# A change to a kernel

A Trainium2 kernel in raw Bass. Each change is traced through the code before it is run; then its result is given, and at the end why.

## The inputs

From the reference program:

~~~python
kernel_name = 'mk_macaron_d1_jaxref_r4_18c11b'
_drawn_inputs = setup_inputs
def setup_inputs(seed: int=0):
    np.random.seed(seed)
    _w = jnp.asarray
    def _L0_attn_setup():
        import jax, jax.numpy as jnp
        import numpy as np
        import math
        E, N, K, R = (256, 16, 4, 64)
        B, L = (2, 512)
        key = jax.random.key(seed)
        ks = jax.random.split(key, 8)
        gn = lambda k, sh, sc: jax.random.normal(k, sh, dtype=jnp.float32) * sc
        W_z = gn(ks[0], (E, E), E ** (-0.5))
        W_params = gn(ks[1], (R + 2 * N, E), E ** (-0.5))
        conv_w = gn(ks[2], (E, 1, K), 0.5)
        dt_std = R ** (-0.5) * 0.1
        W_dt = jax.random.uniform(ks[3], (E, R), jnp.float32, -dt_std, dt_std)
        b_dt = jnp.full((E,), math.log(math.expm1(0.001)), dtype=jnp.float32)
        A_log = jnp.tile(jnp.log(jnp.arange(1, N + 1, dtype=jnp.float32))[None, :], (E, 1))
        D = jnp.ones((E,), dtype=jnp.float32)
        W_out = gn(ks[4], (E, E), E ** (-0.5))
        x = jax.random.normal(ks[5], (B, L, E), dtype=jnp.float32)
        return dict(x=x, W_z=W_z, W_params=W_params, conv_w=conv_w, W_dt=W_dt, b_dt=b_dt, A_log=A_log, D=D, W_out=W_out)
    _L0_attn_in = _L0_attn_setup()
    def _L0_ffn_setup():
        import jax, jax.numpy as jnp
        import numpy as np
        DIM = 256
        HIDDEN = 768
        SCALE = 1.0 / 127.0
        def _dequant(w_int, dtype):
            return w_int.astype(dtype) * jnp.asarray(SCALE, dtype)
        key = jax.random.key(seed)
        k_x, k_g, k_u, k_d = jax.random.split(key, 4)
        x = jax.random.normal(k_x, (4, 512, DIM), dtype=jnp.float32)
        w_gate = jax.random.randint(k_g, (HIDDEN, DIM), -127, 128, dtype=jnp.int32)
        w_up = jax.random.randint(k_u, (HIDDEN, DIM), -127, 128, dtype=jnp.int32)
        w_down = jax.random.randint(k_d, (DIM, HIDDEN), -127, 128, dtype=jnp.int32)
        return {'x': x, 'w_gate': w_gate, 'w_up': w_up, 'w_down': w_down}
    _L0_ffn_in = _L0_ffn_setup()
    _d = {'L0_attn_x': _L0_attn_in['x'], 'L0_attn_W_z': _L0_attn_in['W_z'], 'L0_attn_W_params': _L0_attn_in['W_params'], 'L0_attn_conv_w': _L0_attn_in['conv_w'], 'L0_attn_W_dt': _L0_attn_in['W_dt'], 'L0_attn_b_dt': _L0_attn_in['b_dt'], 'L0_attn_A_log': _L0_attn_in['A_log'], 'L0_attn_D': _L0_attn_in['D'], 'L0_attn_W_out': _L0_attn_in['W_out'], 'L0_ffn_w_gate': _L0_ffn_in['w_gate'], 'L0_ffn_w_up': _L0_ffn_in['w_up'], 'L0_ffn_w_down': _L0_ffn_in['w_down']}
    _x0 = _d['L0_attn_x']
    _d['L0_attn_x'] = jax.random.normal(jax.random.fold_in(jax.random.key(seed), 1), (16, 1024, 256), dtype=_x0.dtype)
    del _x0
    return _d
def setup_inputs(seed=0):
    import zlib
    import numpy as np
    out = dict(_drawn_inputs(seed))
    spreads = {'L0_attn_b_dt': (-6.907255172729492, 0.6), 'L0_attn_D': (1.0, 0.6)}
    factors = {'L0_attn_W_z': 8.0,
     'L0_attn_W_params': 8.0,
     'L0_attn_conv_w': 8.0,
     'L0_attn_W_dt': 8.0,
     'L0_attn_A_log': 8.0,
     'L0_attn_W_out': 8.0}
    for name, (base, spread) in spreads.items():
        noise = np.random.default_rng([zlib.crc32(name.encode()), seed]).standard_normal(out[name].shape)
        drawn = base * np.exp(spread * noise) if base else spread * noise
        out[name] = jnp.asarray(drawn.astype(out[name].dtype))
    for name, factor in factors.items():
        out[name] = (out[name] * factor).astype(out[name].dtype)
    return out
~~~

## The kernel

This version passes the check below. Parts that the changes do not touch are left out, as marked.

~~~python
from contextlib import ExitStack
import numpy as np
import concourse.bass as bass
from concourse import mybir
ALU = mybir.AluOpType
ACT = mybir.ActivationFunctionType
AX_X = mybir.AxisListType.X
F32 = mybir.dt.float32
F32R = mybir.dt.float32r
F16 = mybir.dt.float16
I32 = mybir.dt.int32
P = 128
B, L, E = 16, 1024, 256
HID = 768
N, KW, R = 16, 4, 64
EH = E // P
CH = 512
NC = L // CH
TJ = CH // P
HM = HID // P
AHEAD, DECAYS = 2, 4
TERMS = 2
HIDS = 3
TANHS = 4
BANKS = 6
EPS = 1e-5
A_MIN = 1e-5
XS = 1024.0
Q = 127.0
GATE_HALF = 0.5 / (XS * Q)
H_SCALE = 0.25 / (XS * Q) ** 2
OUT_SCALE = 1.0 / Q
C_ROW, CD_ROW = 64, 96
PROWS = CD_ROW + N
LOOP_FROM, LOOP_TO = 2, 14
AT = {
    "gate": [0.87], "op": [3.88, 3.99, 4.08, 4.42], "ra": [3.44, 4.99, 5.66, 6.46], "dn1": [8.69, 8.72, 15.44, 15.85],
    "rs1": [8.8, 8.9, 16.04, 16.05], "dn2": [22.12, 22.8, 29.25, 31.79], "rs2": [22.88, 23.43, 32.25, 33.28],
    "ln3": [5.25, 9.94], "lr3": [5.75, 9.69], "lx3": [8.74, 12.06], "T3": [9.26, 14.82], "Te3": [9.38, 14.95],
    "Ts3": [11.21, 14.82], "Tl3": [11.26, 15.37], "ln2": [9.7, 16.14], "lr2": [9.64, 15.45], "lx2": [11.19, 17.3],
    "T2": [11.62, 17.93], "Te2": [14.99, 18.7], "ln1": [20.5, 27.62], "lr1": [20.62, 29.25], "lx1": [23.62, 32],
    "T1": [30, 33.76], "Te1": [28.38, 33.37], "Ts1": [30.2, 36.33], "Tl1": [29.38, 42.76], "pm": [18.57, 19.3],
    "pe": [19.2, 19.49], "pl": [20.37], "cv": [19.75, 21.88, 25.25, 26.62], "thcv": [20.44, 22.13, 25.18, 26.25],
    "us": [21.74, 22.69, 26.36, 27.07], "u0": [28.38], "dt": [20.75, 20.12, 24.07, 25.57], "da": [21.5, 20.5, 25.2, 26.07],
    "dl": [22.62, 22.88, 27.57, 27.57], "dp": [22.68, 23.62, 27.64, 28.95], "dt0": [31.18],
    "rm": [26.38, 27.89, 28.38, 30.38], "ai": [29.38, 28.45, 29.75, 34.84], "z": [4.56, 5.69, 4.56, 6.44],
    "thz": [5.68, 5.06, 4.31, 5.68], "zs": [6.56, 6.8, 5.56, 6.68], "gu1": [-2, 7], "gu2": [14, 21], "st": [30, 33.37],
    "ld": [12.51, 14.25], "d": [36.49, 38.99],
    "bc": [-0.1, 0.9, 1.15, 0.9, 1.15, 0.9, 0.9, 0.9, 1.02, 0.9, 0.9, 0.9, 1.52, 0.9, 0.9, 0.9], "cm": [1.4], "ex": [0.02],
}
PACE = {"gu1": 0.9, "gu2": 0.95}
LAGS = {"th": 0.23, "sh": 0.93, "hi": 1.94, "lo": 2.21}
def steps(b):
    ssm, ffn1, ffn2, ln1 = 0 <= b < B, 0 <= b + 1 < B, 0 <= b - 1 < B, 1 <= b + 2 < B
    out = []
    def put(name, i, *ev):
        out.append((AT[name][i], len(out), ev))
    def rows(f, bt):
        for c in range(NC):
            for kind in ("ln", "lr", "lx", "T", "Te") + (("Ts", "Tl") if f != 2 else ()):
                put(f"{kind}{f}", c, kind, f, bt, c)
    def hidden(f, bt):
        for c in range(NC):
            for m in range(HM):
                q = AT[f"gu{f}"][c] + m * PACE[f"gu{f}"]
                for lag, ev in ((0, ("gu",)), (LAGS["th"], ("th", "gu")), (LAGS["sh"], ("sh",)), (LAGS["hi"], ("hi",)),
                                (LAGS["lo"], ("lo",))):
                    out.append((q + lag, len(out), ev + (f, bt, c, m)))
    def down(f, bt):
        for c in range(NC):
            for jp in range(2):
                put(f"dn{f}", 2 * c + jp, "dn", f, bt, c, jp)
                put(f"rs{f}", 2 * c + jp, "rs", f, bt, c, jp)
    if ssm:
        for q in range(2 * N):
            out.append((q, -1, ("scan", b, q // EH, q % EH)))
            out.append((q + AT["cm"][0], len(out), ("cm", b, q // EH, q % EH)))
        for s in range(N):
            out.append((EH * s + AT["bc"][s], len(out), ("bc", b, s)))
        for h in range(EH):
            for c in range(NC):
                put("z", EH * h + c, "z", b, h, c)
                put("thz", EH * h + c, "th", "z", b, h, c)
                put("zs", EH * h + c, "zs", b, h, c)
    for q in range(2 * N):
        row, slot = (b, q + AHEAD) if q + AHEAD < 2 * N else (b + 1, q + AHEAD - 2 * N)
        if 0 <= row < B:
            out.append((q + AT["ex"][0], len(out), ("ex", row, slot // EH, slot % EH)))
    if ffn2:
        put("gate", 0, "gate", b - 1)
        for jp in range(2 * NC):
            put("op", jp, "op", b - 1, jp)
            put("ra", jp, "ra", b - 1, jp)
        rows(3, b - 1)
        hidden(2, b - 1)
        down(2, b - 1)
        for c in range(NC):
            put("st", c, "st", b - 1, c)
    if ffn1:
        hidden(1, b + 1)
        down(1, b + 1)
        rows(2, b + 1)
        for c in range(NC):
            put("pm", c, "pm", b + 1, c)
            put("pe", c, "pe", b + 1, c)
        put("pl", 0, "pl", b + 1)
        for h in range(EH):
            for c in range(NC):
                i = EH * h + c
                put("cv", i, "cv", b + 1, h, c)
                put("thcv", i, "th", "cv", b + 1, h, c)
                put("us", i, "us", b + 1, h, c)
                for kind in ("dt", "da", "dl", "dp", "rm", "ai"):
                    put(kind, i, kind, b + 1, h, c)
            put("d", h, "d", b + 1, h)
        put("u0", 0, "u0", b + 1)
        put("dt0", 0, "dt0", b + 1)
# ... lines 118 to 126 left out
class Counts:
    def __init__(self):
        self.at, self.bank, self.prev, self.total, self.was = {}, {}, {}, {}, {}
        last = {}
        self.slope = {}
        count, jobs, order = {}, 0, {}
        for b in range(-1, B + 1):
            for ev in steps(b):
                kind = ev[0]
                if kind == "T" and ev[1] != 2:
                    self.was[ev] = last.get(("gu", ev[3]))
                elif kind == "hi":
                    self.was[ev] = last.get("dn")
                elif kind == "lx":
                    self.was[ev] = last.get("T")
                if kind in ("lx", "T"):
                    assert last.get("row", "T") != kind, "rows are normalised and transposed in turns"
                    last["row"] = kind
                if kind == "gu":
                    last["gu", ev[3]] = ev + ("up",)
                elif kind == "dn":
                    last["dn"] = ev
                elif kind == "T":
                    last["T"] = ev + (EH - 1,)
                for job in self.jobs(ev):
# ... lines 152 to 163 left out
        one, two = self.total[LOOP_FROM - 1], self.total[LOOP_FROM + 1]
# ... lines 165 to 168 left out
    def jobs(ev):
        kind = ev[0]
        if kind == "gu":
            return [ev + ("gate",), ev + ("up",)]
        if kind == "T":
            return [ev + (h,) for h in range(EH)]
        return [ev] if kind in ("dn", "op", "z", "pm", "cv", "dt", "rm") else []
    @staticmethod
    def increments(ev):
        kind = ev[0]
# ... lines 179 to 181 left out
            return [("xhi", EH)] if ev[1] != 2 else []
        if kind == "cm":
            return [("weighted", 1), ("summed", 1)]
        one = {"bc": "c_spread", "gate": "gated", "pe": "c_high", "u0": "u_first", "dt0": "dt_first", "ai": "acc_begun",
               "d": "du", "da": "sp_exp", "dl": "sp_ln", "dp": "sp_sum", "th": "tanh", "hi": "hi",
               "lo": "lo", "lr": "rstd", "Ts": "lowered", "lx": "normed", "ex": "decay", "scan": "scanned"}
        if kind in one:
            return [(one[kind], {"gate": EH, "da": 2, "dp": 3, "dl": 3, "lr": 4, "Ts": EH}.get(kind, 1))]
        if kind in ("ld", "st"):
            return [(f"{kind}{ev[2]}", 16)]
        return []
def macaron_kernel(nc, x, W_z, W_params, conv_w, W_dt, b_dt, A_log, D, W_out, w_gate, w_up, w_down, out):
    K = Counts()
    with ExitStack() as ctx:
        def sb(name, shape, dt=F32):
            return ctx.enter_context(nc.sbuf_tensor(name, shape, dt))
        def sem(name):
            return ctx.enter_context(nc.semaphore(name))
# ... lines 200 to 212 left out
        hid_hi = sb("hid_hi", [P, HM, CH], F16)
        hid_lo = sb("hid_lo", [P, HM, CH], F16)
        zs = sb("zs", [P, EH, L])
        u = [sb(f"u{i}", [P, EH, 2 + L]) for i in range(2)]
        du = sb("du", [P, EH, L])
        dt = [sb(f"dt{i}", [P, EH, 1 + L]) for i in range(2)]
        params = sb("params", [P, L])
        c_parts = [sb(f"c_parts{i}", [P, L], F32R) for i in range(2)]
        ring = sb("ring", [P, DECAYS + 2 + TERMS, L])
        decay, g, cg = ring[:, 0:DECAYS, :], ring[:, DECAYS:DECAYS + 2, :], ring[:, DECAYS + 2:DECAYS + 2 + TERMS, :]
        acc = [sb(f"acc{i}", [P, EH, L]) for i in range(2)]
# ... lines 224 to 256 left out
        st_p, st_dt = flat[:, o:o + E], flat[:, o + E:o + E + EH * R]
        work = [ctx.enter_context(nc.psum_tensor(f"work{i}", [P, CH], F32)) for i in range(BANKS)]
        c_bank = ctx.enter_context(nc.psum_tensor("c_bank", [P, L], F32))
        ready = [sem(f"bank_ready{i}") for i in range(BANKS)]
        free = [sem(f"bank_free{i}") for i in range(BANKS)]
        S = {s: sem(s) for s in K.slope}
        w_landed, w_set, w_turned, w_kept = sem("w_landed"), sem("w_set"), sem("w_turned"), sem("w_kept")
        s_ident, s_exp, s_set, s_flag, s_fix = sem("s_ident"), sem("s_exp"), sem("s_set"), sem("s_flag"), sem("s_fix")
        def wait(eng, what, step, turn, less=0, apart=False):
            if (what, step) not in K.at:
                return
            s, n = K.at[what, step]
            n -= less
            if what in ("ready", "free"):
                s, slope = (ready if what == "ready" else free)[s], K.bank_slope
            else:
                s, slope = S[s], K.slope[s]
            if turn is not None:
                n = eng.to_reg(turn * slope + n) if apart else turn * slope + n
                if apart:
                    eng.wait_ge(s_set, 1)
            eng.wait_ge(s, n)
        def wait_before(eng, what, step, back, turn):
            before = K.prev[what, step]
            if len(before) >= back:
                wait(eng, what, before[-back], turn)
        def bank(job):
            return work[K.bank[job]]
        def done(job):
            return ready[K.bank[job]]
        def freed(job):
            return free[K.bank[job]]
        def parts(eng, part):
            for b in range(-1, LOOP_FROM):
                part(b, None)
            with eng.Fori(0, (LOOP_TO - LOOP_FROM) // 2) as turn:
                for b in (LOOP_FROM, LOOP_FROM + 1):
                    part(b, turn)
            for b in range(LOOP_TO, B + 1):
                part(b, None)
        def row(b, turn):
            return b if turn is None else turn * 2 + b
# ... lines 299 to 317 left out
            def part(b, turn):
                for ev in steps(b):
                    if ev[0] == "ld":
                        _, bt, c = ev
                        wait(sp, "free", ("dn", 1, bt - 1, c, 1), turn)
                        src = x[row(bt, turn)].rearrange("(c j p) e -> c p j e", c=NC, p=P)[c]
                        sp.dma_start(x_in[:, c * TJ:(c + 1) * TJ, :], src).then_inc(S[f"ld{c}"], 16)
                    elif ev[0] == "st":
                        _, bt, c = ev
                        wait(sp, "free", ("dn", 2, bt, c, 1), turn)
                        dst = out[row(bt, turn)].rearrange("(c j p) e -> c p j e", c=NC, p=P)[c]
                        sp.dma_start(dst, x_fin[:, c * TJ:(c + 1) * TJ, :]).then_inc(S[f"st{c}"], 16)
# ... lines 330 to 333 left out
        def _(pe):
# ... lines 335 to 337 left out
            def turn_group(blocks):
                nonlocal n
                if n >= BANKS:
                    pe.wait_ge(w_kept, n - BANKS + 1)
                for i, src in enumerate(blocks):
                    k, m = src.shape
                    last = pe.transpose(work[n % BANKS][0:m, i * P:i * P + k], src, ident[0:k, 0:k])
                last.then_inc(w_turned, 1)
                n += 1
# ... lines 347 to 362 left out
            def part(b, turn):
                def take(job):
                    s, n = K.at["free", job]
                    if n > 1:
                        n -= 1
                        pe.wait_ge(free[s], n if turn is None else turn * K.bank_slope + n)
                    return bank(job)
                for ev in steps(b):
# ... lines 371 to 401 left out
                    elif kind == "dn":
                        _, f, bt, c, jp = ev
                        wait(pe, "lo", ("lo", f, bt, c, HM - 1), turn)
                        dst = take(ev)
                        for j in range(2):
# ... lines 407 to 411 left out
                        last.then_inc(done(ev), 1)
                    elif kind == "op":
                        _, bt, jp = ev
                        wait(pe, "gated", ("gate", bt), turn)
                        dst = take(ev)
                        for j in range(2):
                            t = (2 * jp + j) * P
# ... lines 419 to 453 left out
                    elif kind == "rm":
                        _, bt, h, c = ev
                        wait(pe, "c_high", ("pe", bt, c), turn)
                        dst = take(ev)
                        pe.matmul(dst[:], inv_a_t[CD_ROW:CD_ROW + N, h * P:(h + 1) * P],
                                  params[CD_ROW:CD_ROW + N, c * CH:(c + 1) * CH],
                                  start=True, stop=True).then_inc(done(ev), 1)
                    elif kind == "bc":
                        _, bt, s = ev
                        wait(pe, "free", ("pm", bt, NC - 1), turn)
                        if s:
                            wait(pe, "weighted", ("cm", bt, s - 1, EH - 1), turn)
                        else:
                            wait(pe, "weighted", ("cm", bt - 1, N - 1, EH - 1), turn)
                        for c in range(NC):
                            last = pe.matmul(c_bank[:, c * CH:(c + 1) * CH], pick[C_ROW:P, s:s + 1].to_broadcast([P - C_ROW, P]),
                                             c_parts[bt % 2][C_ROW:P, c * CH:(c + 1) * CH], start=True, stop=True)
                        last.then_inc(S["c_spread"], 1)
            parts(pe, part)
        @block.scalar
        def _(act):
            act.wait_ge(w_landed, 16 * 11)
            nc.scalar.activation(a_coef[:], a_coef[:], ACT.Exp).then_inc(s_exp, 1)
            act.wait_ge(w_kept, groups)
            act.wait_ge(s_set, 1)
            def part(b, turn):
                for ev in steps(b):
# ... lines 481 to 521 left out
                    elif kind == "hi":
                        _, f, bt, c, m = ev
                        wait(act, "free", ("gu",) + ev[1:] + ("up",), turn)
                        if m == 0:
                            wait(act, "ready", K.was[ev], turn)
                        slot = K.at["hi", ev][1] % HIDS
                        nc.scalar.activation(hid_hi[:, m, :], hid[:, slot, :], ACT.Copy).then_inc(S["hi"], 1)
                    elif kind == "pe":
                        _, bt, c = ev
                        job = ("pm", bt, c)
                        wait(act, "ready", job, turn)
                        wait(act, "ready", ("rm", bt - 1, EH - 1, c), turn)
                        wait(act, "c_spread", ("bc", bt - 2, N - 1), turn)
                        src, t = bank(job), slice(c * CH, (c + 1) * CH)
                        nc.scalar.activation(params[0:R, t], src[0:R, :], ACT.Copy)
                        nc.scalar.activation(params[CD_ROW:CD_ROW + N, t], src[CD_ROW:CD_ROW + N, :], ACT.Copy)
                        nc.scalar.activation(c_parts[bt % 2][C_ROW:C_ROW + N, t], src[C_ROW:C_ROW + N, :], ACT.Copy)
                        nc.scalar.activation(c_parts[bt % 2][CD_ROW:CD_ROW + N, t], src[CD_ROW:CD_ROW + N, :],
                                             ACT.Copy).then_inc(S["c_high"], 1)
                    elif kind == "da":
                        _, bt, h, c = ev
                        job = ("dt",) + ev[1:]
                        wait(act, "ready", job, turn)
                        wait(act, "scanned", ("scan", bt - 2, N - 1, EH - 1), turn)
                        y = dt[bt % 2][:, h, 1 + c * CH:1 + (c + 1) * CH]
# ... lines 547 to 551 left out
                    elif kind == "dl":
                        _, bt, h, c = ev
                        wait(act, "sp_exp", ("da", bt, h, c), turn)
                        wait(act, "sp_sum", ("dp", bt, h - 1, c) if h else ("dp", bt - 1, EH - 1, c), turn)
                        nc.scalar.activation(sp_l[:, c, :], dt[bt % 2][:, h, 1 + c * CH:1 + (c + 1) * CH], ACT.Copy,
                                             bias=1.0).then_inc(S["sp_ln"], 1)
                        wait(act, "sp_ln", ev, turn, less=2)
                        nc.scalar.activation(sp_v[:, c, :], sp_l[:, c, :], ACT.Copy, bias=-1.0).then_inc(S["sp_ln"], 1)
                        wait(act, "sp_ln", ev, turn, less=1)
                        nc.scalar.activation(sp_l[:, c, :], sp_l[:, c, :], ACT.Ln).then_inc(S["sp_ln"], 1)
                    elif kind == "ex":
                        _, bt, s, h = ev
                        if s == 0 and h == 0:
                            wait(act, "dt_first", ("dt0", bt), turn)
                        before = K.prev["decay", ev]
                        if len(before) >= DECAYS:
                            wait(act, "scanned", ("scan",) + before[-DECAYS][1:], turn)
                        slot = K.at["decay", ev][1] % DECAYS
                        nc.scalar.activation(decay[:, slot, :], dt[bt % 2][:, h, 0:L], ACT.Exp,
                                             scale=a_coef[:, h, s:s + 1]).then_inc(S["decay"], 1)
            parts(act, part)
        @block.gpsimd
        def _(pool):
# ... lines 575 to 580 left out
            def part(b, turn):
                for ev in steps(b):
# ... lines 583 to 604 left out
                    elif kind == "dp":
                        _, bt, h, c = ev
                        y = dt[bt % 2][:, h, 1 + c * CH:1 + (c + 1) * CH]
                        wait(pool, "sp_ln", ("dl", bt, h, c), turn)
                        nc.gpsimd.tensor_tensor(sp_l[:, c, :], sp_l[:, c, :], sp_v[:, c, :],
                                                ALU.subtract).then_inc(S["sp_sum"], 1)
                        wait(pool, "sp_sum", ev, turn, less=2)
                        nc.gpsimd.tensor_tensor(y, sp_l[:, c, :], y, ALU.add).then_inc(S["sp_sum"], 1)
                        wait(pool, "sp_sum", ev, turn, less=1)
                        nc.gpsimd.tensor_tensor(y, sp_r[:, c, :], y, ALU.add).then_inc(S["sp_sum"], 1)
                    elif kind == "gate":
                        _, bt = ev
                        for h in range(EH):
                            wait(pool, "summed", ("cm", bt, N - 1, h), turn)
                            if h == 0:
                                wait(pool, "free", ("z", bt, EH - 1, NC - 1), turn)
                            nc.gpsimd.tensor_tensor(acc[bt % 2][:, h, :], acc[bt % 2][:, h, :], zs[:, h, :],
                                                    ALU.mult).then_inc(S["gated"], 1)
                    elif kind == "cm":
                        _, bt, s, h = ev
                        if s == 0 and h == 0:
                            wait(pool, "acc_begun", ("ai", bt, EH - 1, NC - 1), turn)
                        wait(pool, "weighted", ev, turn)
                        wait_before(pool, "summed", ev, 2, turn)
                        slot = K.at["weighted", ev][1] % TERMS
                        nc.gpsimd.tensor_tensor(acc[bt % 2][:, h, :], acc[bt % 2][:, h, :], cg[:, slot, :],
                                                ALU.add).then_inc(S["summed"], 1)
                    elif kind == "d":
                        _, bt, h = ev
                        if h == 0:
                            wait(pool, "u_first", ("u0", bt), turn)
                        wait(pool, "scanned", ("scan", bt - 1, N - 1, h), turn)
                        nc.gpsimd.tensor_tensor(du[:, h, :], u[bt % 2][:, h, 1:1 + L], u[bt % 2][:, h, 0:L],
                                                ALU.subtract).then_inc(S["du"], 1)
            parts(pool, part)
        @block.vector
        def _(dve):
            own = 0
            def then(ins):
                nonlocal own
                own += 1
                ins.then_inc(w_set, 1)
                dve.wait_ge(w_set, own)
# ... lines 648 to 676 left out
            def keep(copies):
                nonlocal n
                dve.wait_ge(w_turned, n + 1)
                for dst, src in copies(work[n % BANKS]):
                    last = nc.vector.tensor_copy(dst, src)
                last.then_inc(w_kept, 1)
                n += 1
# ... lines 684 to 704 left out
            def program(with_tiny):
                def part(b, turn):
                    for ev in steps(b):
# ... lines 708 to 749 left out
                        elif kind == "ra":
                            _, bt, jp = ev
                            job = ("op", bt, jp)
                            t = slice(2 * jp, 2 * jp + 2)
                            wait(dve, f"st{jp // 2}", ("st", bt - 1, jp // 2), turn)
                            wait(dve, "ready", job, turn)
                            nc.vector.tensor_tensor(
                                x_fin[:, t, :].rearrange("p j e -> p (j e)"), bank(job)[:],
                                x_mid[bt % 2][:, t, :].rearrange("p j e -> p (j e)"), ALU.add).then_inc(freed(job), 1)
                        elif kind == "zs":
                            _, bt, h, c = ev
                            job = ("z",) + ev[1:]
                            wait(dve, "tanh", ("th",) + job, turn)
                            wait(dve, "gated", ("gate", bt - 1), turn)
                            nc.vector.scalar_tensor_tensor(zs[:, h, c * CH:(c + 1) * CH], tanh[:, K.at["tanh", ("th",) + job][1] % TANHS, :], 1.0,
                                                           bank(job)[:], ALU.add, ALU.mult).then_inc(freed(job), 1)
                        elif kind == "pl":
                            _, bt = ev
                            for c in range(NC):
                                job = ("pm", bt, c)
                                wait(dve, "c_high", ("pe", bt, c), turn)
                                low = c_parts[bt % 2][CD_ROW:CD_ROW + N, c * CH:(c + 1) * CH]
                                nc.vector.tensor_tensor(low, bank(job)[CD_ROW:CD_ROW + N, :], low.bitcast(F32),
                                                        ALU.subtract).then_inc(freed(job), 1)
                        elif kind == "us":
                            _, bt, h, c = ev
                            job = ("cv",) + ev[1:]
                            wait(dve, "tanh", ("th",) + job, turn)
                            wait(dve, "du", ("d", bt - 2, EH - 1), turn)
                            nc.vector.scalar_tensor_tensor(u[bt % 2][:, h, 2 + c * CH:2 + (c + 1) * CH],
                                                           tanh[:, K.at["tanh", ("th",) + job][1] % TANHS, :], 1.0, bank(job)[:],
                                                           ALU.add, ALU.mult).then_inc(freed(job), 1)
                        elif kind == "u0":
                            _, bt = ev
                            wait(dve, "free", ("cv", bt, EH - 1, 0), turn)
                            nc.vector.tensor_copy(u[bt % 2][:, :, 1:2], u[bt % 2][:, :, 2:3]).then_inc(S["u_first"], 1)
# ... lines 786 to 788 left out
                            nc.vector.tensor_copy(dt[bt % 2][:, :, 0:1], dt[bt % 2][:, :, 1:2]).then_inc(S["dt_first"], 1)
                        elif kind == "ai":
# ... lines 791 to 793 left out
                            wait(dve, "ready", job, turn)
                            wait(dve, "u_first", ("u0", bt), turn)
                            nc.vector.tensor_tensor(t, bank(job)[:], u[bt % 2][:, h, 1 + c * CH:1 + (c + 1) * CH],
                                                    ALU.mult).then_inc(freed(job), 1)
                            wait(dve, "free", job, turn)
                            nc.vector.scalar_tensor_tensor(t, u[bt % 2][:, h, 2 + c * CH:2 + (c + 1) * CH], d_skip[:, h:h + 1], t,
                                                           ALU.mult, ALU.subtract).then_inc(S["acc_begun"], 1)
                        elif kind == "scan":
                            _, bt, s, h = ev
                            i, a = K.at["scanned", ev][1] % 2, K.at["decay", ("ex",) + ev[1:]][1] % DECAYS
                            if s == 0:
                                wait(dve, "du", ("d", bt, h), turn)
                            wait(dve, "decay", ("ex",) + ev[1:], turn)
                            was = K.prev["scanned", ev][-2:]
                            if len(was) == 2:
                                wait(dve, "weighted", ("cm",) + was[0][1:], turn)
                            scan = nc.vector.tensor_tensor_scan(g[:, i, :], du[:, h, :], decay[:, a, :], 0.0, ALU.add, ALU.mult)
                            if not with_tiny:
                                scan.then_inc(S["scanned"], 1)
                                continue
                            _, k = K.at["scanned", ev]
                            at = 4 * (k - 1) if turn is None else turn * (4 * K.slope["scanned"]) + 4 * (k - 1)
                            scan.then_inc(s_fix, 1)
                            before = K.prev["weighted", ("cm",) + ev[1:]][-TERMS:]
                            if len(before) == TERMS:
                                wait(dve, "summed", before[0], turn)
                            v = cg[:, K.at["weighted", ("cm",) + ev[1:]][1] % TERMS, :]
                            nc.vector.scalar_tensor_tensor(v, dt[bt % 2][:, h, 0:L], tiny[:, h, s:s + 1], u[bt % 2][:, h, 1:1 + L],
                                                           ALU.mult, ALU.mult).then_inc(s_fix, 1)
                            dve.wait_ge(s_fix, at + 2)
                            nc.vector.tensor_tensor_scan(v, decay[:, a, :], v, 0.0, ALU.mult, ALU.add).then_inc(s_fix, 1)
                            dve.wait_ge(s_fix, at + 3)
                            nc.vector.tensor_scalar(g[:, i, :], g[:, i, :], kept[:, h, s:s + 1], None, ALU.mult).then_inc(s_fix, 1)
                            dve.wait_ge(s_fix, at + 4)
                            nc.vector.tensor_tensor(g[:, i, :], g[:, i, :], v, ALU.add).then_inc(S["scanned"], 1)
                        elif kind == "cm":
                            _, bt, s, h = ev
                            i, k = K.at["weighted", ev][1] % 2, K.at["weighted", ev][1] % TERMS
                            wait(dve, "scanned", ("scan",) + ev[1:], turn)
                            wait(dve, "c_spread", ("bc", bt, s), turn)
                            was = K.prev["weighted", ev][-TERMS:]
                            if len(was) == TERMS:
                                wait(dve, "summed", was[0], turn)
                            nc.vector.scalar_tensor_tensor(cg[:, k, :], g[:, i, :], inv_a[:, h, s:s + 1], c_bank[:],
                                                           ALU.mult, ALU.mult).then_inc(S["weighted"], 1)
                parts(dve, part)
            with dve.If(n_tiny > 0):
# ... lines 841 to 843 left out
INS = ("L0_attn_x", "L0_attn_W_z", "L0_attn_W_params", "L0_attn_conv_w", "L0_attn_W_dt", "L0_attn_b_dt", "L0_attn_A_log",
       "L0_attn_D", "L0_attn_W_out", "L0_ffn_w_gate", "L0_ffn_w_up", "L0_ffn_w_down")
def kernel(**inputs):
    import concourse.bacc as bacc
    from concourse.bass_utils import run_bass_kernel_spmd
    nc = bacc.Bacc("TRN2", target_bir_lowering=False, num_devices=1, dynamic_dma_scratch_size=1024)
    arrays, args = {}, []
    for name in INS:
        a = np.ascontiguousarray(inputs[name])
        arrays[name] = a
        args.append(nc.dram_tensor(name, a.shape, mybir.dt.from_np(a.dtype), kind="ExternalInput").ap())
    out = nc.dram_tensor("out", (B, L, E), F32, kind="ExternalOutput").ap()
    macaron_kernel(nc, *args, out)
    return run_bass_kernel_spmd(nc, [arrays], core_ids=[0]).results[0]["out"]
~~~

## The check

Each version is built for the chip and then run in the instruction-level simulator with its race detector on. The run must end, and the outputs must be finite and agree with the reference within bounds. A version can fail by a data race, a semaphore race, a deadlock, NaN or inf, wrong values, a read of memory that it has not written, or a refusal by the build. The simulator fills memory that was never written with NaN and refuses most reads of bytes that still belong to an earlier tile.

## Change 1, to the kernel above

~~~diff
--- before.py
+++ after.py
@@ -22,7 +22,7 @@
 TERMS = 2
 HIDS = 3
 TANHS = 4
-BANKS = 6
+BANKS = 4
 EPS = 1e-5
 A_MIN = 1e-5
 XS = 1024.0
@@ -34,63 +34,74 @@
 PROWS = CD_ROW + N
 LOOP_FROM, LOOP_TO = 2, 14
 AT = {
-    "gate": [0.87], "op": [3.88, 3.99, 4.08, 4.42], "ra": [3.44, 4.99, 5.66, 6.46], "dn1": [8.69, 8.72, 15.44, 15.85],
-    "rs1": [8.8, 8.9, 16.04, 16.05], "dn2": [22.12, 22.8, 29.25, 31.79], "rs2": [22.88, 23.43, 32.25, 33.28],
-    "ln3": [5.25, 9.94], "lr3": [5.75, 9.69], "lx3": [8.74, 12.06], "T3": [9.26, 14.82], "Te3": [9.38, 14.95],
-    "Ts3": [11.21, 14.82], "Tl3": [11.26, 15.37], "ln2": [9.7, 16.14], "lr2": [9.64, 15.45], "lx2": [11.19, 17.3],
-    "T2": [11.62, 17.93], "Te2": [14.99, 18.7], "ln1": [20.5, 27.62], "lr1": [20.62, 29.25], "lx1": [23.62, 32],
-    "T1": [30, 33.76], "Te1": [28.38, 33.37], "Ts1": [30.2, 36.33], "Tl1": [29.38, 42.76], "pm": [18.57, 19.3],
-    "pe": [19.2, 19.49], "pl": [20.37], "cv": [19.75, 21.88, 25.25, 26.62], "thcv": [20.44, 22.13, 25.18, 26.25],
-    "us": [21.74, 22.69, 26.36, 27.07], "u0": [28.38], "dt": [20.75, 20.12, 24.07, 25.57], "da": [21.5, 20.5, 25.2, 26.07],
-    "dl": [22.62, 22.88, 27.57, 27.57], "dp": [22.68, 23.62, 27.64, 28.95], "dt0": [31.18],
-    "rm": [26.38, 27.89, 28.38, 30.38], "ai": [29.38, 28.45, 29.75, 34.84], "z": [4.56, 5.69, 4.56, 6.44],
-    "thz": [5.68, 5.06, 4.31, 5.68], "zs": [6.56, 6.8, 5.56, 6.68], "gu1": [-2, 7], "gu2": [14, 21], "st": [30, 33.37],
-    "ld": [12.51, 14.25], "d": [36.49, 38.99],
-    "bc": [-0.1, 0.9, 1.15, 0.9, 1.15, 0.9, 0.9, 0.9, 1.02, 0.9, 0.9, 0.9, 1.52, 0.9, 0.9, 0.9], "cm": [1.4], "ex": [0.02],
+    "scan0": [0.4, 0.4], "cm": [1.4], "bc": [0.6], "ex": [0.02], "db": [-0.9, 15.1], "gate": [17.5, 0.87],
+    "ld": [12.5, 14.25], "ln1": [20.5, 27.6], "gu1": [-2.0, 7.0], "dn1": [8.7, 9.0, 15.4, 15.7],
+    "ln2": [9.7, 16.1], "pm": [18.6, 19.3], "cv": [19.75, 21.9, 25.25, 26.6], "dt": [20.1, 20.75, 24.0, 25.5],
+    "d": [30.0, 31.0], "u0": [27.4], "dt0": [31.2], "rm": [27.5, 28.2, 28.9, 30.4], "z": [4.5, 5.0, 5.5, 6.4],
+    "op": [3.9, 4.2, 4.5, 4.8], "ln3": [5.5, 12.3], "gu2": [14.0, 21.0], "dn2": [22.1, 22.8, 29.2, 30.0],
+    "st": [30.0, 33.4],
 }
 PACE = {"gu1": 0.9, "gu2": 0.95}
-LAGS = {"th": 0.23, "sh": 0.93, "hi": 1.94, "lo": 2.21}
+LAG = {
+    "th": [0.23], "sh": [0.6], "hi": [1.2], "lo": [1.5],
+    "lr1": [0.4, 0.4], "lx1": [2.0, 2.0], "T1": [3.0, 3.0], "Te1": [3.2, 3.2], "Ts1": [3.3, 3.3], "Tl1": [3.4, 3.4],
+    "lr2": [0.4, 0.4], "lx2": [1.2, 1.2], "T2": [1.8, 1.8], "Te2": [2.0, 2.0],
+    "lr3": [0.4, 0.4], "lx3": [1.6, 1.6], "T3": [2.2, 2.2], "Te3": [2.4, 2.4], "Ts3": [2.5, 2.5], "Tl3": [2.6, 2.6],
+    "rs1": [0.3, 0.3, 0.3, 0.3], "rs2": [0.3, 0.3, 0.3, 0.3], "ra": [0.3, 0.3, 0.3, 0.3],
+    "thz": [0.23, 0.23, 0.23, 0.23], "zs": [0.6, 0.6, 0.6, 0.6], "pe": [0.3, 0.3], "pl": [0.6, 0.6],
+    "thcv": [0.23, 0.23, 0.23, 0.23], "us": [0.6, 0.6, 0.6, 0.6],
+    "da": [0.5, 0.5, 0.5, 0.5], "dl": [2.0, 2.0, 2.0, 2.0], "dp": [2.5, 2.5, 2.5, 2.5], "ai": [0.6, 0.6, 0.6, 0.6],
+}
 def steps(b):
     ssm, ffn1, ffn2, ln1 = 0 <= b < B, 0 <= b + 1 < B, 0 <= b - 1 < B, 1 <= b + 2 < B
     out = []
+    def at(t, *ev):
+        out.append((t, len(out), ev))
     def put(name, i, *ev):
-        out.append((AT[name][i], len(out), ev))
+        at(AT[name][i], *ev)
+    def after(name, lag, i, *ev):
+        at(AT[name][i] + LAG[lag][i], *ev)
     def rows(f, bt):
         for c in range(NC):
-            for kind in ("ln", "lr", "lx", "T", "Te") + (("Ts", "Tl") if f != 2 else ()):
-                put(f"{kind}{f}", c, kind, f, bt, c)
+            put(f"ln{f}", c, "ln", f, bt, c)
+            for kind in ("lr", "lx", "T", "Te") + (("Ts", "Tl") if f != 2 else ()):
+                after(f"ln{f}", f"{kind}{f}", c, kind, f, bt, c)
     def hidden(f, bt):
         for c in range(NC):
             for m in range(HM):
                 q = AT[f"gu{f}"][c] + m * PACE[f"gu{f}"]
-                for lag, ev in ((0, ("gu",)), (LAGS["th"], ("th", "gu")), (LAGS["sh"], ("sh",)), (LAGS["hi"], ("hi",)),
-                                (LAGS["lo"], ("lo",))):
-                    out.append((q + lag, len(out), ev + (f, bt, c, m)))
+                at(q, "gu", f, bt, c, m)
+                at(q + LAG["th"][0], "th", "gu", f, bt, c, m)
+                for kind in ("sh", "hi", "lo"):
+                    at(q + LAG[kind][0], kind, f, bt, c, m)
     def down(f, bt):
         for c in range(NC):
             for jp in range(2):
                 put(f"dn{f}", 2 * c + jp, "dn", f, bt, c, jp)
-                put(f"rs{f}", 2 * c + jp, "rs", f, bt, c, jp)
+                after(f"dn{f}", f"rs{f}", 2 * c + jp, "rs", f, bt, c, jp)
     if ssm:
-        for q in range(2 * N):
-            out.append((q, -1, ("scan", b, q // EH, q % EH)))
-            out.append((q + AT["cm"][0], len(out), ("cm", b, q // EH, q % EH)))
-        for s in range(N):
-            out.append((EH * s + AT["bc"][s], len(out), ("bc", b, s)))
+        for q in range(EH * N):
+            h, s = q // N, q % N
+            out.append((q + (AT["scan0"][h] if s == 0 else 0), -1, ("scan", b, s, h)))
+            at(q + AT["cm"][0], "cm", b, s, h)
+            at(q + AT["bc"][0], "bc", b, s, h)
+        for h in range(EH):
+            put("db", h, "db", b, h)
+        put("gate", 0, "gate", b, 0)
         for h in range(EH):
             for c in range(NC):
                 put("z", EH * h + c, "z", b, h, c)
-                put("thz", EH * h + c, "th", "z", b, h, c)
-                put("zs", EH * h + c, "zs", b, h, c)
-    for q in range(2 * N):
-        row, slot = (b, q + AHEAD) if q + AHEAD < 2 * N else (b + 1, q + AHEAD - 2 * N)
+                after("z", "thz", EH * h + c, "th", "z", b, h, c)
+                after("z", "zs", EH * h + c, "zs", b, h, c)
+    for q in range(EH * N):
+        row, slot = (b, q + AHEAD) if q + AHEAD < EH * N else (b + 1, q + AHEAD - EH * N)
         if 0 <= row < B:
-            out.append((q + AT["ex"][0], len(out), ("ex", row, slot // EH, slot % EH)))
+            at(q + AT["ex"][0], "ex", row, slot % N, slot // N)
     if ffn2:
-        put("gate", 0, "gate", b - 1)
+        put("gate", 1, "gate", b - 1, 1)
         for jp in range(2 * NC):
             put("op", jp, "op", b - 1, jp)
-            put("ra", jp, "ra", b - 1, jp)
+            after("op", "ra", jp, "ra", b - 1, jp)
         rows(3, b - 1)
         hidden(2, b - 1)
         down(2, b - 1)
@@ -102,16 +113,19 @@
         rows(2, b + 1)
         for c in range(NC):
             put("pm", c, "pm", b + 1, c)
-            put("pe", c, "pe", b + 1, c)
-        put("pl", 0, "pl", b + 1)
+            after("pm", "pe", c, "pe", b + 1, c)
+            after("pm", "pl", c, "pl", b + 1, c)
         for h in range(EH):
             for c in range(NC):
                 i = EH * h + c
                 put("cv", i, "cv", b + 1, h, c)
-                put("thcv", i, "th", "cv", b + 1, h, c)
-                put("us", i, "us", b + 1, h, c)
-                for kind in ("dt", "da", "dl", "dp", "rm", "ai"):
-                    put(kind, i, kind, b + 1, h, c)
+                after("cv", "thcv", i, "th", "cv", b + 1, h, c)
+                after("cv", "us", i, "us", b + 1, h, c)
+                put("dt", i, "dt", b + 1, h, c)
+                for kind in ("da", "dl", "dp"):
+                    after("dt", kind, i, kind, b + 1, h, c)
+                put("rm", i, "rm", b + 1, h, c)
+                after("rm", "ai", i, "ai", b + 1, h, c)
             put("d", h, "d", b + 1, h)
         put("u0", 0, "u0", b + 1)
         put("dt0", 0, "dt0", b + 1)
@@ -182,11 +196,11 @@
             return [("xhi", EH)] if ev[1] != 2 else []
         if kind == "cm":
             return [("weighted", 1), ("summed", 1)]
-        one = {"bc": "c_spread", "gate": "gated", "pe": "c_high", "u0": "u_first", "dt0": "dt_first", "ai": "acc_begun",
+        one = {"bc": "c_spread", "gate": "gated", "db": "du_in", "pe": "c_high", "u0": "u_first", "dt0": "dt_first", "ai": "acc_begun",
                "d": "du", "da": "sp_exp", "dl": "sp_ln", "dp": "sp_sum", "th": "tanh", "hi": "hi",
                "lo": "lo", "lr": "rstd", "Ts": "lowered", "lx": "normed", "ex": "decay", "scan": "scanned"}
         if kind in one:
-            return [(one[kind], {"gate": EH, "da": 2, "dp": 3, "dl": 3, "lr": 4, "Ts": EH}.get(kind, 1))]
+            return [(one[kind], {"da": 2, "dp": 3, "dl": 3, "lr": 4, "Ts": EH}.get(kind, 1))]
         if kind in ("ld", "st"):
             return [(f"{kind}{ev[2]}", 16)]
         return []
@@ -257,6 +271,7 @@
         st_p, st_dt = flat[:, o:o + E], flat[:, o + E:o + E + EH * R]
         work = [ctx.enter_context(nc.psum_tensor(f"work{i}", [P, CH], F32)) for i in range(BANKS)]
         c_bank = ctx.enter_context(nc.psum_tensor("c_bank", [P, L], F32))
+        du_bank = ctx.enter_context(nc.psum_tensor("du_bank", [P, L], F32))
         ready = [sem(f"bank_ready{i}") for i in range(BANKS)]
         free = [sem(f"bank_free{i}") for i in range(BANKS)]
         S = {s: sem(s) for s in K.slope}
@@ -412,7 +427,7 @@
                         last.then_inc(done(ev), 1)
                     elif kind == "op":
                         _, bt, jp = ev
-                        wait(pe, "gated", ("gate", bt), turn)
+                        wait(pe, "gated", ("gate", bt, EH - 1), turn)
                         dst = take(ev)
                         for j in range(2):
                             t = (2 * jp + j) * P
@@ -459,10 +474,12 @@
                                   params[CD_ROW:CD_ROW + N, c * CH:(c + 1) * CH],
                                   start=True, stop=True).then_inc(done(ev), 1)
                     elif kind == "bc":
-                        _, bt, s = ev
+                        _, bt, s, h = ev
                         wait(pe, "free", ("pm", bt, NC - 1), turn)
                         if s:
-                            wait(pe, "weighted", ("cm", bt, s - 1, EH - 1), turn)
+                            wait(pe, "weighted", ("cm", bt, s - 1, h), turn)
+                        elif h:
+                            wait(pe, "weighted", ("cm", bt, N - 1, h - 1), turn)
                         else:
                             wait(pe, "weighted", ("cm", bt - 1, N - 1, EH - 1), turn)
                         for c in range(NC):
@@ -531,7 +548,7 @@
                         job = ("pm", bt, c)
                         wait(act, "ready", job, turn)
                         wait(act, "ready", ("rm", bt - 1, EH - 1, c), turn)
-                        wait(act, "c_spread", ("bc", bt - 2, N - 1), turn)
+                        wait(act, "c_spread", ("bc", bt - 2, N - 1, EH - 1), turn)
                         src, t = bank(job), slice(c * CH, (c + 1) * CH)
                         nc.scalar.activation(params[0:R, t], src[0:R, :], ACT.Copy)
                         nc.scalar.activation(params[CD_ROW:CD_ROW + N, t], src[CD_ROW:CD_ROW + N, :], ACT.Copy)
@@ -559,6 +576,11 @@
                         nc.scalar.activation(sp_v[:, c, :], sp_l[:, c, :], ACT.Copy, bias=-1.0).then_inc(S["sp_ln"], 1)
                         wait(act, "sp_ln", ev, turn, less=1)
                         nc.scalar.activation(sp_l[:, c, :], sp_l[:, c, :], ACT.Ln).then_inc(S["sp_ln"], 1)
+                    elif kind == "db":
+                        _, bt, h = ev
+                        wait(act, "du", ("d", bt, h), turn)
+                        wait(act, "scanned", ("scan", bt, N - 1, h - 1) if h else ("scan", bt - 1, N - 1, EH - 1), turn)
+                        nc.scalar.activation(du_bank[:], du[:, h, :], ACT.Copy).then_inc(S["du_in"], 1)
                     elif kind == "ex":
                         _, bt, s, h = ev
                         if s == 0 and h == 0:
@@ -613,17 +635,16 @@
                         wait(pool, "sp_sum", ev, turn, less=1)
                         nc.gpsimd.tensor_tensor(y, sp_r[:, c, :], y, ALU.add).then_inc(S["sp_sum"], 1)
                     elif kind == "gate":
-                        _, bt = ev
-                        for h in range(EH):
-                            wait(pool, "summed", ("cm", bt, N - 1, h), turn)
-                            if h == 0:
-                                wait(pool, "free", ("z", bt, EH - 1, NC - 1), turn)
-                            nc.gpsimd.tensor_tensor(acc[bt % 2][:, h, :], acc[bt % 2][:, h, :], zs[:, h, :],
-                                                    ALU.mult).then_inc(S["gated"], 1)
+                        _, bt, h = ev
+                        wait(pool, "summed", ("cm", bt, N - 1, h), turn)
+                        for c in range(NC):
+                            wait(pool, "free", ("z", bt, h, c), turn)
+                        nc.gpsimd.tensor_tensor(acc[bt % 2][:, h, :], acc[bt % 2][:, h, :], zs[:, h, :],
+                                                ALU.mult).then_inc(S["gated"], 1)
                     elif kind == "cm":
                         _, bt, s, h = ev
-                        if s == 0 and h == 0:
-                            wait(pool, "acc_begun", ("ai", bt, EH - 1, NC - 1), turn)
+                        if s == 0:
+                            wait(pool, "acc_begun", ("ai", bt, h, NC - 1), turn)
                         wait(pool, "weighted", ev, turn)
                         wait_before(pool, "summed", ev, 2, turn)
                         slot = K.at["weighted", ev][1] % TERMS
@@ -633,7 +654,7 @@
                         _, bt, h = ev
                         if h == 0:
                             wait(pool, "u_first", ("u0", bt), turn)
-                        wait(pool, "scanned", ("scan", bt - 1, N - 1, h), turn)
+                        wait(pool, "du_in", ("db", bt - 1, h), turn)
                         nc.gpsimd.tensor_tensor(du[:, h, :], u[bt % 2][:, h, 1:1 + L], u[bt % 2][:, h, 0:L],
                                                 ALU.subtract).then_inc(S["du"], 1)
             parts(pool, part)
@@ -760,17 +781,16 @@
                             _, bt, h, c = ev
                             job = ("z",) + ev[1:]
                             wait(dve, "tanh", ("th",) + job, turn)
-                            wait(dve, "gated", ("gate", bt - 1), turn)
+                            wait(dve, "gated", ("gate", bt - 1, h), turn)
                             nc.vector.scalar_tensor_tensor(zs[:, h, c * CH:(c + 1) * CH], tanh[:, K.at["tanh", ("th",) + job][1] % TANHS, :], 1.0,
                                                            bank(job)[:], ALU.add, ALU.mult).then_inc(freed(job), 1)
                         elif kind == "pl":
-                            _, bt = ev
-                            for c in range(NC):
-                                job = ("pm", bt, c)
-                                wait(dve, "c_high", ("pe", bt, c), turn)
-                                low = c_parts[bt % 2][CD_ROW:CD_ROW + N, c * CH:(c + 1) * CH]
-                                nc.vector.tensor_tensor(low, bank(job)[CD_ROW:CD_ROW + N, :], low.bitcast(F32),
-                                                        ALU.subtract).then_inc(freed(job), 1)
+                            _, bt, c = ev
+                            job = ("pm", bt, c)
+                            wait(dve, "c_high", ("pe", bt, c), turn)
+                            low = c_parts[bt % 2][CD_ROW:CD_ROW + N, c * CH:(c + 1) * CH]
+                            nc.vector.tensor_tensor(low, bank(job)[CD_ROW:CD_ROW + N, :], low.bitcast(F32),
+                                                    ALU.subtract).then_inc(freed(job), 1)
                         elif kind == "us":
                             _, bt, h, c = ev
                             job = ("cv",) + ev[1:]
@@ -802,12 +822,12 @@
                             _, bt, s, h = ev
                             i, a = K.at["scanned", ev][1] % 2, K.at["decay", ("ex",) + ev[1:]][1] % DECAYS
                             if s == 0:
-                                wait(dve, "du", ("d", bt, h), turn)
+                                wait(dve, "du_in", ("db", bt, h), turn)
                             wait(dve, "decay", ("ex",) + ev[1:], turn)
                             was = K.prev["scanned", ev][-2:]
                             if len(was) == 2:
                                 wait(dve, "weighted", ("cm",) + was[0][1:], turn)
-                            scan = nc.vector.tensor_tensor_scan(g[:, i, :], du[:, h, :], decay[:, a, :], 0.0, ALU.add, ALU.mult)
+                            scan = nc.vector.tensor_tensor_scan(g[:, i, :], du_bank[:], decay[:, a, :], 0.0, ALU.add, ALU.mult)
                             if not with_tiny:
                                 scan.then_inc(S["scanned"], 1)
                                 continue
@@ -830,7 +850,7 @@
                             _, bt, s, h = ev
                             i, k = K.at["weighted", ev][1] % 2, K.at["weighted", ev][1] % TERMS
                             wait(dve, "scanned", ("scan",) + ev[1:], turn)
-                            wait(dve, "c_spread", ("bc", bt, s), turn)
+                            wait(dve, "c_spread", ("bc", bt, s, h), turn)
                             was = K.prev["weighted", ev][-TERMS:]
                             if len(was) == TERMS:
                                 wait(dve, "summed", was[0], turn)
~~~

### Trace

1. Hunks in order.
 - `BANKS` goes from 6 to 4.
 - `AT` loses its follower entries and `LAG` now places followers after their job. `scan0` and `db` are new.
 - `steps`: scans run h outer, s inner (`h, s = q // N, q % N`). `bc` is one per (s, h), `gate` one per h, `pl` one per c.
 - `increments`: `db` raises `du_in`, `gate` raises 1.
 - PSUM gains `du_bank` [P, L] F32.
 - PE: keys of `op` and `bc`. ACT: `pe` key, new `db`. Pool: `gate`, `cm`, `d` waits. DVE: `zs`, `pl`, `scan`, `cm`.

2. PSUM space. `work` is 4 × 2 KiB, `c_bank` 4 KiB (two banks), `du_bank` 4 KiB (two banks): 16 KiB of 16 KiB. It fits exactly.

3. Operands. `db` is an ACT copy of 1024 fp32 from SBUF to PSUM: a 4-byte write, legal by the Trainium skill's PSUM page. The scan's inputs are `du_bank[:]` in PSUM and `decay` in SBUF, so only one tensor comes from PSUM, as that page requires of VectorE. GpSimd's `d` still touches only SBUF.

4. `du_bank` hand-over. `db(b,0)` at -0.9 waits `("d", b, 0)` (30.0 of the previous part) and `("scan", b-1, 15, 1)` (31 there). `db(b,1)` at 15.1 waits `("scan", b, 15, 0)` at 15 and precedes scan(b,0,1) at 16.4, which waits `du_in`. Does ACT ever write while DVE reads? Both directions carry a wait. In the tiny branch only the first scan reads `du_bank`, and `scanned` rises on the last instruction. The first row has no earlier scan, so `wait` returns. Ordered.

5. `du`: `d(b+1,0)` at 30.0 waits `("db", b, 0)` and h = 1 waits the one at 15.1. No scan reads `du` any more, so the replaced `scanned` wait is covered. `u0` at 27.4 follows the last `us` (26.6 + 0.6 = 27.2) on DVE, and `d` waits `u_first`.

6. `c_bank`. First trip: bc(b,0,0) at 0.6 waits cm(b-1,15,1). Middle: at q = 16, s = 0, h = 1, the wait is on cm(b,15,0) at 16.4, and bc stands at 16.6. Last: q = 31 at 31.6 waits cm q = 30 at 31.4, and cm 31 is at 32.4. `cm` waits its own `c_spread`. `pe` holds the `c_parts` parity until bc(bt-2,15,1). These orders close.

7. `gate` and `acc`. gate(b,0) at 17.5 follows cm(b,15,0) at 16.4 and the zs of h = 0 (5.1, 5.6). gate(b,1) is at 0.87 of the next part, after cm 31 at 32.4. zs of h = 1 at 6.1 waits gate(b-1,1). `op` at 3.9 waits gate(bt,1), whose count comes after gate(bt,0). Pool's `cm` at s = 0 waits `ai` of its own h. `ai` rewrites `acc` at 28.1 or later, behind `rm`, which follows `op` on PE. Nothing loose here.

8. `pl` per c: at 19.2 and 19.9, after `pe` at 18.9 and 19.6. `bc` waits the free of pm(NC-1), raised by DVE's later instruction of the two, with the same reach as before.

9. Are there backward waits, where an engine stands at an early time and awaits a later one? One is `ex` of slot 0 of row b+1, at q = 30, time 30.02, where ACT does `wait(act, "dt_first", ("dt0", bt), turn)`. `dt0` is on DVE at 31.2. ACT is thus stopped at 30.02 until DVE has passed everything up to 31.2. The old table had 30.02 against 31.18 and passed, so the question is what DVE meets between those times that needs ACT after 30.02.

10. New entries there: scan 30 and 31 need ex at 28.02 and 29.02; cm 29 and bc are ACT-free; rs2 at 30.3 needs dn2 and hidden parts of 27.25; ai at 31.0 needs rm 30.4. Those are harmless. The row-normalising chain also moved: `ln1[1]` = 27.6 gives T1 30.6, Te1 30.8, Ts1 30.9, Tl1 31.0. In the old table Te1 was 28.38 and 33.37, and Ts1 30.2 and 36.33: every Te1 lay before ex 30.02, or together with its Ts1 after dt0.

11. Which engine runs `Te`? Its code is left out, but the old table bounds it. `T` is a PE job in PSUM, so an evacuation cannot be on GpSimd. If Te1 (28.38) were on DVE, it would stand before cm q = 27 (28.4). PE would stop at bc 28.9, which waits that cm, and never reach T1 at 30: the passing version would hang. If `Te` waits for its transpose, it is therefore on ACT.

12. Which engine runs `Ts`? Its lines are left out. It has its own count, `"Ts": "lowered"` with EH, next to `xhi`. `zs`, `us`, printed followers of the same naming, are DVE instructions that free their bank. A `Ts` on DVE reading the bank that ACT's `Te` reads must be ordered behind `xhi`, since ScalarE and VectorE on one PSUM bank collide even for reads. A `Ts` on ACT would escape the cycle. This placement is inferred, not printed.

13. With `Ts` on DVE, in part(-1), where `rows(1, 1)` and ex(0,0,0) both appear to be present: ACT is at ex 30.02 awaiting dt0 (DVE 31.2). DVE is at Ts1 30.9 awaiting `xhi` from Te1 (ACT 30.8). ACT cannot issue Te1 before ex finishes its wait, and DVE cannot issue dt0 before Ts1. That is a cycle on two in-order queues, met before the first scan.

14. Fewer banks: near the end PE's jobs are rm 28.9, dn2 29.2, dn2 30.0, rm 30.4, then two for T1. If banks rotate (the assignment is left out), T1 takes those freed by ai 29.5 and rs2 29.5, so four banks do not by themselves block there.

15. Weighing: the `du_bank`, `c_bank` and gate hand-overs all close by printed waits, and space and operands are legal. The remaining fault is the crossed order ex 30.02 / Te1 30.8 on ACT against Ts1 30.9 / dt0 31.2 on DVE. It would be certain on every schedule if `Ts` is on DVE, which is likely though its line is unseen. The forecast is a deadlock in the prologue part.

Verdict before the run: it deadlocks (chance of passing: 39 in 100).

### Result

The version failed with a data race.

~~~text
RaceCondition: Single-core race (core 0)
WRITE(hid_hi) without proper synchronization with prior op READ(hid_hi) which is PE instruction #136, but this WRITE is only synchronized with PE instructions through #131.
Prior Instruction I-364 :  PE Matmult wait:S[bank_free0]>=5 out=[dt.float32@work0_set:[[512, 128], [1, 256]]] in=[dt.float16@wd_t_set:[[1536, 128], [1, 256]], dt.float16@hid_hi_set:[[3072, 128], [1, 128]]] start_tensor_calc=True stop_tensor_calc=False tile_size=(128, 128) tile_position=(0, 0) 
Current Instruction I-5268 : ACT Activation wait:S[bank_free1]>=5 out=[dt.float16@hid_hi_set:[[3072, 128], [1, 512]]] in=[dt.float32@hid_set+512:[[1536, 128], [1, 512]], 0, 1, 0] func=ActivationFunctionType.Copy  update:S[hi]++1
~~~

## Trying a fix

ACT's write reads `hid` at +512, slot 1 of three, and starts at `hid_hi` offset 0. The seventh `hi` has count 7 and 7 % 3 = 1, so it is ("hi", 1, 0, 1, 0). PE's #136 is the first matmul of the first `dn`; #131 is how far ACT has synchronised. Only m == 0 waits for `K.was`, the last `dn` earlier in the list. `LAG["hi"]` 1.2 puts this event at 8.2, before dn1 8.7 and 9.0, so no `dn` is recorded. Likewise 15.2 precedes 15.4 and 15.7, and 22.2 precedes 22.8. The old 1.94 gives 8.94, still before the moved 9.0. A lag of 2.05 passes every pair and stays below `lo`'s old 2.21. The moved table likely has a second crossing, steps 9 to 13: `dt0` must also precede ex 30.02.

~~~diff
--- before.py
+++ after.py
@@ -38,5 +38,5 @@
     "ld": [12.5, 14.25], "ln1": [20.5, 27.6], "gu1": [-2.0, 7.0], "dn1": [8.7, 9.0, 15.4, 15.7],
     "ln2": [9.7, 16.1], "pm": [18.6, 19.3], "cv": [19.75, 21.9, 25.25, 26.6], "dt": [20.1, 20.75, 24.0, 25.5],
-    "d": [30.0, 31.0], "u0": [27.4], "dt0": [31.2], "rm": [27.5, 28.2, 28.9, 30.4], "z": [4.5, 5.0, 5.5, 6.4],
+    "d": [30.0, 31.0], "u0": [27.4], "dt0": [29.0], "rm": [27.5, 28.2, 28.9, 30.4], "z": [4.5, 5.0, 5.5, 6.4],
     "op": [3.9, 4.2, 4.5, 4.8], "ln3": [5.5, 12.3], "gu2": [14.0, 21.0], "dn2": [22.1, 22.8, 29.2, 30.0],
     "st": [30.0, 33.4],
@@ -44,5 +44,5 @@
 PACE = {"gu1": 0.9, "gu2": 0.95}
 LAG = {
-    "th": [0.23], "sh": [0.6], "hi": [1.2], "lo": [1.5],
+    "th": [0.23], "sh": [0.6], "hi": [2.05], "lo": [2.21],
     "lr1": [0.4, 0.4], "lx1": [2.0, 2.0], "T1": [3.0, 3.0], "Te1": [3.2, 3.2], "Ts1": [3.3, 3.3], "Tl1": [3.4, 3.4],
     "lr2": [0.4, 0.4], "lx2": [1.2, 1.2], "T2": [1.8, 1.8], "Te2": [2.0, 2.0],
~~~

Each first `hi` now stands at 9.05, 16.05, 23.05 or 0.05, after both readers of the previous chunk. The last `lo` values, 4.71, 13.71, 20.96 and 27.96, precede their `dn`, and 2.21 precedes the slot's reuse by `sh` at 3.3. `dt0` at 29.0 follows the last `dp` at 28.0 and precedes ex 30.02. Bank order is untouched. The risk is another crossed event in left-out waits of the rewritten table. Chance of passing: 68 in 100.

The patched version failed with a data race.

~~~text
RaceCondition: Single-core race (core 0)
READ(acc0) without proper synchronization with prior op WRITE(acc0) which is Pool instruction #60, but this READ is only synchronized with Pool instructions through #59.
Prior Instruction I-7890 :  PL TensorTensor wait:S[weighted]>=1 out=[dt.float32@acc0_set:[[2048, 128], [1, 1024]]] in=[dt.float32@acc0_set:[[2048, 128], [1, 1024]], dt.float32@ring_set+7168:[[8192, 128], [1, 1024]]] op=AluOpType.add  update:S[summed]++1
Current Instruction I-7894 :  PL TensorTensor wait:S[weighted]>=2 out=[dt.float32@acc0_set:[[2048, 128], [1, 1024]]] in=[dt.float32@acc0_set:[[2048, 128], [1, 1024]], dt.float32@ring_set+6144:[[8192, 128], [1, 1024]]] op=AluOpType.add  update:S[summed]++1
~~~

### A second try, on top of the first

The run shows that the `hid_hi` race is gone, and with it any deadlock in the prologue, since row 0's accumulation is reached. A fault of the change that the first one hid now shows. Pool's first `cm` writes `acc0`, h = 0, as instruction #60. The next reads the same 1024 elements after `weighted` >= 2, synchronised with Pool only through #59. `wait_before(pool, "summed", ev, 2, turn)` waits for the `cm` two events back. With h alternating, that was the previous writer of the same half. `h, s = q // N, q % N` makes the immediately preceding `cm` that writer, and for the second event `len(before)` is 1, so nothing is waited for. Queue order does not supply completion. A repair can wait one event back. DVE's `was` waits with `TERMS` guard ring slots, which still rotate by two, and `gate` names its own `cm`.

~~~diff
--- before.py
+++ after.py
@@ -647,5 +647,5 @@
                             wait(pool, "acc_begun", ("ai", bt, h, NC - 1), turn)
                         wait(pool, "weighted", ev, turn)
-                        wait_before(pool, "summed", ev, 2, turn)
+                        wait_before(pool, "summed", ev, 1, turn)
                         slot = K.at["weighted", ev][1] % TERMS
                         nc.gpsimd.tensor_tensor(acc[bt % 2][:, h, :], acc[bt % 2][:, h, :], cg[:, slot, :],
~~~

`before[-1]` is the previous `cm`, the last writer of the same half of `acc`, so each addition starts on a completed one; at s = 0 the wait is merely stronger. It names an earlier event on Pool's own queue, so it closes no cycle, and no count or space changes. What remains is a hidden fault later in the rows: a left-out wait, the loop's counts, or the branch with tiny decays. The other printed waits order their hand-overs when recounted. Chance of passing: 77 in 100.

The patched version passed the check.

The pass confirms the lag and the one-back wait together; the patched version was not run on a chip. It cures both faults. `wait_before` orders more than the data needs only where `cm` changes halves. Moving `dt0` was a guess at the left-out `Ts` lines, and no run tested it alone. The first try's "must" was too strong: the version before the change passed with `dt0` at 31.18, after ex 30.02. Raising `lo` kept it behind `hi`, but the lines of `lo` are left out as well. The margin of 9.05 over 9.0 is thin: an assert beside `last.get("dn")` would hold it.

## Why change 1 failed

The rule, from the first message: a write may start only once another engine's last read of the same bytes is known to be complete. On ACT the guard is `if m == 0: wait(act, "ready", K.was[ev], turn)`, and its target comes from table order. Before the change, 8.94 followed 8.69 and 8.72, so it named the chunk's second `dn`. In part -1 of the failing table `K.was[ev]` is None, and `wait` returns at once.

The Trainium skill's architecture overview calls unsynchronised access from two engines a real hazard, so a chip could multiply by the wrong chunk (not run).

The second rule, from the second message: an addition on Pool that reads what the preceding one wrote needs a wait that covers that one's count or an explicit drain between them, on one queue as well.

The trace in hindsight. No step visited `hid_hi`. Step 1 noted that "`LAG` now places followers after their job", but the trace never asked which waits are derived from table order. The shortened "hi" lag, 1.94 to 1.2, against `self.was[ev] = last.get("dn")` showed the fault.

Step 13's deadlock rested on an inferred engine for `Ts`. The run of the change stopped at the race, and both later runs had `dt0` at 29.0, before ex at 30.02, so none confirms or refutes it. The patched version has no such crossing.

Step 7 also closed too soon, with "Nothing loose here": it followed `acc` between `ai`, `cm`, `gate` and `op`, but not from one Pool `cm` to the next. The unchanged line `wait_before(pool, "summed", ev, 2, turn)` against the new order of s and h showed that fault, and the run of the first try bears it out. Step 15 was therefore wrong to call the crossed order the remaining fault: two races were still in the change.

To carry over. When a schedule table is retimed or reordered, recheck each wait derived from its order (`last.get("dn")`) or from a fixed distance back (`wait_before`). Where the target comes from list order, the last reader's entry must still precede the next writer's. Where it lies a fixed distance back, the wait must still cover the last use of the same bytes. Both must hold in every chunk and in the prologue.
